# A change to a kernel

A Trainium2 kernel in raw Bass. Each change is traced through the code before it is run; then its result is given, and at the end why.

## The inputs

The reference program's inputs, by name, type and shape:

~~~text
L0_attn_x: float32 [8, 512, 128]
L0_attn_w_in: float32 [128, 128]
L0_attn_log_lambda: float32 [128]
L0_attn_w_out: float32 [128, 128]
L0_attn_D_skip: float32 [128]
L0_attn_ln1_g: float32 [128]
L0_attn_ln1_b: float32 [128]
L0_attn_ln2_g: float32 [128]
L0_attn_ln2_b: float32 [128]
L0_attn_w1: float32 [256, 128]
L0_attn_b1: float32 [256]
L0_attn_w2: float32 [128, 256]
L0_attn_b2: float32 [128]
L0_ffn_router_w: float32 [8, 128]
L0_ffn_w1: float32 [8, 256, 128]
L0_ffn_w2: float32 [8, 128, 256]
L1_attn_Wq: float32 [128, 128]
L1_attn_Wk: float32 [128, 128]
L1_attn_Wv: float32 [128, 128]
L1_attn_Wo: float32 [128, 128]
L1_ffn_gate_w: float32 [128, 8]
L1_ffn_bias: float32 [8]
L1_ffn_up_w: float32 [8, 128, 512]
L1_ffn_up_b: float32 [8, 512]
L1_ffn_down_w: float32 [8, 512, 128]
L1_ffn_down_b: float32 [8, 128]
L1_ffn_sw_up: float32 [128, 512]
L1_ffn_sb_up: float32 [512]
L1_ffn_sw_down: float32 [512, 128]
L1_ffn_sb_down: float32 [128]
~~~

## The kernel

This version passes the check below. Parts that the changes do not touch are left out, as marked.

~~~python
import concourse.bass as bass
from concourse import mybir
from contextlib import ExitStack
# ... lines 4 to 9 stand in the diff
P = 128
B, T = 8, 512
TB = T // P
NT = B * TB
E = 8
F0 = 2
# ... lines 16 to 21 stand in the diff
NEG = -1e30
BIG = 3e38
VEC = ['L0_attn_log_lambda', 'L0_attn_D_skip', 'L0_attn_ln1_g', 'L0_attn_ln1_b', 'L0_attn_ln2_g',
       'L0_attn_ln2_b', 'L0_attn_b1', 'L1_ffn_sb_up']
LAM, DSK, G1, B1V, G2, B2V, HB, SBU = 0, 1, 2, 3, 4, 5, 6, 8
# ... lines 27 to 29 left out
def hold(eng, sem, count):
    eng.wait_ge(sem, count)
    if not isinstance(count, int):
        eng.sem_inc(hold.pace[eng.engine])
def setup(nc, s, A, sem, sb):
# ... lines 35 to 37 left out
    uprow = sb("uprow", [E * F1, P])
    rtrow = sb("rtrow", [E, P])
    brow = sb("brow", [1, 2 * P + E])
# ... lines 41 to 46 stand in the diff
    w_in = sem("w_in")
    cst, cst2, chain, lam_in, lam_r, win_r = (sem(n) for n in ("cst", "cst2", "chain_setup", "lam_in", "lam_r", "win_r"))
    turned, evac_a, evac_v = sem("turned"), sem("evac_a"), sem("evac_v")
# ... lines 50 to 55 left out
    jobs.append([(nat[:, k, :], P) for k in (4, 5, 8, 9)] + [s.m2T[:, :]])
    jobs.append([(nat[:, k, :], P) for k in (6, 7)] + [wq_t[:, :, :].rearrange("p k d -> p (k d)")])
    jobs.append([(win[:, :], P)] + [s.winT[:, :]])
# ... lines 59 to 70 stand in the diff
            sp.dma_start(nat[:, 1, :], A['L0_attn_w_out']).then_inc(w_in, 16)
            sp.dma_start(nat[:, 2:4, :], A['L0_attn_w1'].rearrange("(c p) d -> p c d", p=P)).then_inc(w_in, 16)
            sp.dma_start(nat[:, 4:6, :], A['L0_attn_w2'].rearrange("p (c d) -> p c d", c=2)).then_inc(w_in, 16)
            for k, name in enumerate(['L1_attn_Wq', 'L1_attn_Wk', 'L1_attn_Wv', 'L1_attn_Wo']):
                sp.dma_start(nat[:, 6 + k, :], A[name]).then_inc(w_in, 16)
            sp.dma_start(rtrow[:, :], A['L0_ffn_router_w']).then_inc(w_in, 16)
            sp.dma_start(brow[:, 0:P], A['L0_attn_b2'].rearrange("(a n) -> a n", a=1)).then_inc(w_in, 16)
            sp.dma_start(brow[:, 2 * P:2 * P + E], A['L1_ffn_bias'].rearrange("(a n) -> a n", a=1)).then_inc(w_in, 16)
# ... lines 79 to 85 stand in the diff
            sp.dma_start(stage[:, 2 * E:4 * E, :].rearrange("p (e c) f -> p e (c f)", e=E),
# ... lines 87 to 92 stand in the diff
            pool.memset(s.ident[:, :], 0.0).then_inc(cst, 1)
# ... lines 94 to 100 stand in the diff
            pool.affine_select(out=s.later[:, :], in_=s.later[:, :], compare_op=ALU.is_ge, fill=NEG, base=0,
                               pattern=[[-1, P]], channel_multiplier=1).then_inc(cst, 1)
            pool.affine_select(out=s.laterT[:, :], in_=s.laterT[:, :], compare_op=ALU.is_ge, fill=NEG, base=0,
                               pattern=[[1, P]], channel_multiplier=-1).then_inc(cst, 1)
            for e in range(E):
                pool.memset(s.rev[:, e:e + 1], float(E - e)).then_inc(cst, 1)
            pool.memset(s.eps1[:, :], EPS).then_inc(cst, 1)
            pool.memset(s.eps2[:, :], EPS * EPS).then_inc(cst, 1)
# ... lines 109 to 121 stand in the diff
            act.activation(lamc[:, 0:1], s.vec[:, LAM:LAM + 1], ACT.Sigmoid).then_inc(lam_in, 1)
            for g in range(0, len(jobs), 2):
                act.wait_ge(turned, 5 + g + 1)
                w = P * (len(jobs[g]) - 1)
                act.copy(jobs[g][-1], s.ps[:, (g % 4) * 512:(g % 4) * 512 + w]).then_inc(evac_a, 1)
        @block.vector
        def _(dve):
# ... lines 129 to 133 left out
            bank = lambda k, w: s.ps[:, k * 512:k * 512 + w]
# ... lines 135 to 157 left out
        def _(pe):
# ... lines 159 to 167 left out
            pe.matmul(at(7, P, 2 * P), one[:, :], one[:, :], start=True, stop=True).then_inc(turned, 1)
            for r in range(3):
                m = pe.matmul(at(4, 64 + r, 65 + r), sel[:, r, :], one[:, 0:1], start=True, stop=True)
            m.then_inc(turned, 1)
            for g, job in enumerate(jobs):
                if g >= 4:
                    pe.wait_ge(*((evac_a, (g - 4) // 2 + 1) if g % 2 == 0 else (evac_v, 5 + (g - 4) // 2 + 1)))
                if g == len(jobs) - 1:
                    pe.wait_ge(win_r, 1)
# ... lines 177 to 210 stand in the diff
    two = range(2)
    u0 = [sb(f"u0{k}", [P, TB, P]) for k in two]
    n1 = [sb(f"n1{k}", [P, TB, P]) for k in two]
# ... lines 214 to 219 left out
    mu = [sb(f"mu{k}", [P, TB]) for k in two]
# ... lines 221 to 225 left out
     h_turned, h_ready, hid_ready, hm_ready, mlp_ready, x_done, x1b_ready) = (sem(n) for n in names)
    chain = sem("chain_lru")
    psT = [s.ps[:, 512 * k:512 * k + 512] for k in (0, 1)]
    psU = [s.ps[:, 512 * k:512 * k + 512] for k in (2, 3)]
    psX = [s.ps[:, 512 * k:512 * k + 512] for k in (4, 5)]
    flat = lambda t: t[:, :, :].rearrange("p j d -> p (j d)")
    KCH = 12
    with nc.Block() as block:
        @block.vector
        def _(dve):
            with dve.Fori(0, B // 2) as i:
                n = [0]
                def link(ins):
                    n[0] += 1
                    ins.then_inc(chain, 1)
                def settle():
                    hold(dve, chain, KCH * i + n[0])
                for k in two:
                    tiles = bass.ds(2 * TB * i + TB * k, TB)
# ... lines 245 to 277 left out
                for k in two:
# ... lines 279 to 282 left out
                    xs = s.X[:, bass.ds(2 * TB * i + TB * k, TB), :]
# ... lines 284 to 287 left out
        def _(pool):
            with pool.Fori(0, B // 2) as i:
                for k in two:
                    hold(pool, n2_ready, 2 * i + (k + 1))
                    pool.tensor_tensor(x1[k][:, :, :], x1[k][:, :, :], s.b2row[:, :, :], ALU.add).then_inc(x1b_ready, 1)
        @block.scalar
        def _(act):
# ... lines 295 to 312 left out
        def _(pe):
# ... lines 314 to 346 left out
def normalise(dve, s, nb, mu, r, i, chain, count):
    tiles = bass.ds(TB * i, TB)
    dve.tensor_copy(mu[:, :], s.mv[:, tiles, 0])
    dve.tensor_copy(r[:, :], s.rstd[:, tiles])
    dve.tensor_copy(nb[:, :, :], s.X[:, tiles, :]).then_inc(chain, 1)
    hold(dve, chain, count)
    for j in range(TB):
# ... lines 354 to 374 stand in the diff
                    hold(dve, logit_ready, b + 1)
                    dve.tensor_copy(s.L[:, bass.ds(TB * b, TB), :], psL[k]).then_inc(logit_read, 1)
            dve.wait_ge(logit_read, B)
            n = [B]
            def link(ins):
                n[0] += 1
                ins.then_inc(chain, 1)
                dve.wait_ge(chain, n[0])
            wide = [P, NT, E]
            rev = s.rev[:, :].unsqueeze(1).broadcast_to(wide)
            bc = lambda t: t.unsqueeze(2).broadcast_to(wide)
# ... lines 386 to 388 left out
            for top, hot in ((s.top[:, 0, :], s.hot[:, 0, :, :]), (s.top[:, 1, :], s.hot[:, 1, :, :])):
                link(dve.tensor_reduce(top, s.L[:, :, :], AX.X, ALU.max))
                link(dve.tensor_tensor(hot, s.L[:, :, :], bc(top), ALU.is_equal))
                link(dve.tensor_tensor(hot, hot, rev, ALU.mult))
# ... lines 393 to 398 stand in the diff
                link(dve.tensor_scalar(s.gt[:, :], s.top[:, 1, :], 1.0, None, ALU.add))
                link(dve.reciprocal(s.top[:, 0, :], s.gt[:, :]))
                link(dve.tensor_tensor(s.top[:, 1, :], s.top[:, 1, :], s.top[:, 0, :], ALU.mult))
            else:
                dve.nop().then_inc(exp_in, 1)
                dve.wait_ge(exp_ready, 1)
                link(dve.tensor_tensor(s.gt[:, :], s.top[:, 0, :], s.top[:, 1, :], ALU.add))
# ... lines 406 to 439 stand in the diff
                    m.then_inc(turned, 1)
                for k in two:
                    pe.wait_ge(xs_ready, 2 * i + (k + 1))
# ... lines 443 to 574 stand in the diff
             "mc_ready", "mt_ps", "q2_ready", "st_ready", "p_ready", "pv_ready", "o_ready", "ot_ps", "a_ready",
             "at_ps", "af_ready", "wo_ps", "x_done", "misc_free")
    q = {n: sem(n + "t") for n in names}
    chain = sem("chain_t")
    zeroed = sem("zeroed")
# ... lines 580 to 588 left out
    bank = lambda k: s.ps[:, 512 * k:512 * k + 512]
# ... lines 590 to 594 left out
    def place(u):
        heads, tiles = units[u]
# ... lines 597 to 608 left out
    with nc.Block() as block:
        @block.sync
        def _(sp):
            sp.wait_ge(zeroed, 4)
            with sp.Fori(0, B) as b:
                hold(sp, q["q_ready"], NPJ * b + NPJ)
                for g in range(HG):
                    sp.dma_start(KZ[SLAB * g:SLAB * g + SLAB, g:H:HG, :].bitcast(F32),
                                 Kd[SLAB * g:SLAB * g + SLAB, :, :].bitcast(F32))\
                      .then_inc(q["kz_in"], 16)
                hold(sp, q["kz_in"], 16 * HG * b + 16 * HG)
        @block.vector
        def _(dve):
            dve.sem_inc(q["s_read"], 2)
            dve.wait_ge(zeroed, 4)
            NL = 2 + 2 * G
            with dve.Fori(0, B) as b:
                n = [0]
                def link(ins):
                    n[0] += 1
                    ins.then_inc(chain, 1)
                    hold(dve, chain, NL * b + n[0])
                tiles = bass.ds(TB * b, TB)
# ... lines 632 to 671 left out
                def outputs(gg):
                    hold(dve, q["pv_ready"], G * b + (gg + 1))
                    dve.tensor_copy(OT[:, :], PV).then_inc(q["o_ready"], 1)
                    hold(dve, q["ot_ps"], G * b + (gg + 1))
                    v = MISC.rearrange("p (t g c) -> p t g c", t=TB, g=HG)
                    link(dve.reciprocal(s.rd[:, :, :], v[:, :, :, DH]))
                    dst = AT[:, :, HG * DH * gg:HG * DH * gg + HG * DH].rearrange("p t (g d) -> p t g d", d=DH)
                    dve.tensor_tensor(dst, v[:, :, :, 0:DH], s.rd[:, :, :].unsqueeze(3).broadcast_to([P, TB, HG, DH]), ALU.mult)\
                       .then_inc(q["a_ready"], 1)
# ... lines 681 to 718 left out
        def _(pool):
            pool.memset(KZ[:, :, :].bitcast(F32), 0.0).then_inc(zeroed, 1)
            pool.memset(Vz[:, :, :, :], 0.0).then_inc(zeroed, 1)
            pool.memset(Mc[:, :, :], 0.0).then_inc(zeroed, 1)
            pool.wait_ge(zeroed, 3)
            pool.memset(Vz[:, :, :, DH:DH + 1], 1.0).then_inc(zeroed, 1)
        @block.tensor
        def _(pe):
            with pe.Fori(0, B) as b:
# ... lines 728 to 770 left out
                def values(gg):
# ... lines 772 to 774 left out
                    for kt in range(TB):
                        for g in range(HG):
                            c, col = where[g, kt]
# ... lines 778 to 780 left out
                def turn(gg):
                    pe.wait_ge(q["o_ready"], G * b + (gg + 1))
                    if gg + 1 < G:
                        pe.wait_ge(q["q2_ready"], G * b + (gg + 2))
                    for t in range(TB):
                        w = pe.transpose(MISC[:, t * P:t * P + P], OT[:, t * P:t * P + P], s.ident[:, :])
                    w.then_inc(q["ot_ps"], 1)
# ... lines 788 to 817 left out
def build(nc, A, out):
    with ExitStack() as ctx:
        def allocator(stack):
            return lambda name, shape, dt=F32: stack.enter_context(nc.sbuf_tensor(name, shape, dt))
        def sem(name):
            return ctx.enter_context(nc.semaphore(name))
        sb = allocator(ctx)
        hold.pace = {e.engine: sem(f"pace_{n}") for n, e in
                     (("dve", nc.vector), ("act", nc.scalar), ("pool", nc.gpsimd), ("sp", nc.sync))}
        def phase(fn, *args, buffers=True):
            with ExitStack() as own:
                fn(nc, s, *args, sem, *([allocator(own)] if buffers else []))
        s = Shared()
        s.ps = ctx.enter_context(nc.psum_tensor("ps", [P, 8 * 512], F32))
        s.X = sb("X", [P, NT, P])
        s.x_in = (s.X[:, :, :], ctx.enter_context(nc.semaphore("x_in")))
        s.ident, s.identb = sb("ident", [P, P]), sb("identb", [P, P], BF16)
        s.later, s.laterT = sb("later", [P, P], BF16), sb("laterT", [P, P], BF16)
        s.rev, s.eps1, s.eps2 = sb("rev", [P, E]), sb("eps1", [P, 1]), sb("eps2", [P, 1])
        s.junk = sb("junk", [P, 1])
# ... lines 838 to 843 stand in the diff
        s.swup, s.swdn = sb("swup", [P, F1 * P]), sb("swdn", [P, F1, P])
        s.st, s.mvt, s.mv = sb("st", [P, TB, 6]), sb("mvt", [P, TB, 2]), sb("mv", [P, NT, 2])
        s.std, s.std2, s.rstd, s.rr = (sb(n, [P, NT]) for n in ("std", "std2", "rstd", "rr"))
        s.mu, s.r = [sb(f"muc{k}", [P, TB]) for k in range(2)], [sb(f"rc{k}", [P, TB]) for k in range(2)]
        s.rd = sb("rd", [P, TB, HG])
        s.nb, s.xs = [sb(f"nb{k}", [P, TB, P]) for k in range(2)], [sb(f"xs{k}", [P, T]) for k in range(2)]
        s.b2row = s.bcast[:, 0:P].unsqueeze(1).broadcast_to([P, TB, P])
# ... lines 851 to 864 stand in the diff
            with ExitStack() as own:
                setup(nc, s, A, sem, allocator(own))
# ... lines 867 to 869 left out
            ffn(0)
        phase(stats_c, buffers=False)
# ... lines 872 to 899 stand in the diff
    import numpy as _np
    import concourse.bacc as _bacc
# ... lines 902 to 905 left out
    for name in _INS:
        a = _np.ascontiguousarray(inputs[name])
        arrays[f"in_{name}_dram"] = a
        args[name] = nc.dram_tensor(f"in_{name}_dram", a.shape, _mybir.dt.from_np(a.dtype), kind="ExternalInput").ap()
# ... lines 910 to 913 left out
~~~

## The check

Each version is built for the chip and then run in the instruction-level simulator with its race detector on. The run must end, and the outputs must be finite and agree with the reference within bounds. A version can fail by a data race, a semaphore race, a deadlock, NaN or inf, wrong values, a read of memory that it has not written, or a refusal by the build. The simulator fills memory that was never written with NaN and refuses most reads of bytes that still belong to an earlier tile. The race detector takes semaphore waits and drains, with what follows from them, as order. Queue order serves between TensorE's matmuls and transposes, except in the row-tile case below; on another engine it does not order a compute instruction's write after an earlier compute instruction's read, whatever the distance. It also counts as data races, when nothing orders them, two engines on one PSUM bank and 32-partition quadrant, reads included; two matmuls from different row tiles of one tiling mode into one bank and quadrant; and two Pool instructions in which different Q7 cores both read or both write the same 16 partitions, the cores being counted from each operand's start partition. A wait on an engine's compute instruction covers its earlier compute instructions. Most reads of SBUF or PSUM bytes last written under another tensor's name are refused, padding included.

## Change 1, to the kernel above

~~~diff
--- before.py
+++ after.py
@@ -4,6 +4,7 @@
 F32 = mybir.dt.float32
 F32R = mybir.dt.float32r
 BF16 = mybir.dt.bfloat16
+I32 = mybir.dt.int32
 ALU = mybir.AluOpType
 ACT = mybir.ActivationFunctionType
 AX = mybir.AxisListType
@@ -16,6 +17,9 @@
 F1 = 4
 H, DH = 16, 8
 HG = 4
+NG = 2
+GT = NT // NG
+GS = -(-(2 * GT + E - 1) // 8) * 8
 G = H // HG
 SLAB = P // HG
 EPS = 1e-5
@@ -41,6 +45,7 @@
     sel = sb("sel", [1, 3, P])
     one = sb("one", [1, P])
     lamc = sb("lamc", [P, 2])
+    zero = sb("zero", [P, P])
     win = sb("win", [P, P])
     wq_t = sb("wq_t", [P, 2, P])
     x_in = s.x_in
@@ -59,12 +64,10 @@
     with nc.Block() as block:
         @block.sync
         def _(sp):
-            n = 0
             for k, name in enumerate(VEC):
                 r = [0, 1, 2, 3, 4, 5, 6, 8][k]
                 a = A[name].rearrange("(c p) -> c p", p=P)
                 sp.dma_start(vrow[r:r + a.shape[0], :], a).then_inc(w_in, 16)
-                n += 1
             sp.dma_start(x_in[0], A['L0_attn_x'].rearrange("b (j p) d -> p (b j) d", p=P)).then_inc(x_in[1], 16)
             sp.dma_start(uprow[:, :], A['L1_ffn_up_b'].rearrange("e (c p) -> (e c) p", p=P)).then_inc(w_in, 16)
             sp.dma_start(nat[:, 0, :], A['L0_attn_w_in']).then_inc(w_in, 16)
@@ -79,7 +82,6 @@
             sp.dma_start(s.down9[0:E, :], A['L1_ffn_down_b']).then_inc(w_in, 16)
             sp.dma_start(s.down9[E:E + 1, :], A['L1_ffn_sb_down'].rearrange("(a n) -> a n", a=1)).then_inc(w_in, 16)
             sp.dma_start(s.gateW[:, :], A['L1_ffn_gate_w']).then_inc(w_in, 16)
-            n += 14
             sp.dma_start(s.swup[:, :], A['L1_ffn_sw_up']).then_inc(w_in, 16)
             sp.dma_start(s.swdn[:, :, :], A['L1_ffn_sw_down'].rearrange("(c p) d -> p c d", p=P)).then_inc(w_in, 16)
             sp.dma_start(stage[:, 0:2 * E, :], A['L0_ffn_w1'].rearrange("e (c p) d -> p (e c) d", p=P)).then_inc(w_in, 16)
@@ -87,6 +89,9 @@
                          A['L0_ffn_w2'].rearrange("e p f -> p e f")).then_inc(w_in, 16)
             sp.dma_start(s.up[:, :, :], A['L1_ffn_up_w'].rearrange("e p f -> p e f")).then_inc(w_in, 16)
             sp.dma_start(s.down[:, :, :], A['L1_ffn_down_w'].rearrange("e (c p) d -> p (e c) d", p=P)).then_inc(w_in, 16)
+            sp.wait_ge(cst, 7)
+            sp.dma_start(s.xslots.rearrange("(n p) d -> p n d", p=P), zero[:, :].unsqueeze(1).broadcast_to([P, NG * GS, P]))\
+              .then_inc(s.zeroed, 16)
         loads = len(VEC) + 14 + 1 + 6
         @block.gpsimd
         def _(pool):
@@ -94,7 +99,16 @@
             pool.memset(s.identb[:, :], 0.0).then_inc(cst, 1)
             pool.memset(s.later[:, :], 0.0).then_inc(cst, 1)
             pool.memset(s.laterT[:, :], 0.0).then_inc(cst, 1)
-            pool.wait_ge(cst, 4)
+            pool.memset(s.before[:, :], 1.0).then_inc(cst, 1)
+            pool.memset(zero[:, :], 0.0).then_inc(cst, 1)
+            pool.memset(s.keep[:, :], 1.0).then_inc(cst, 1)
+            pool.wait_ge(cst, 7)
+            pool.affine_select(out=s.before[:, :], in_=s.before[:, :], compare_op=ALU.is_gt, fill=0.0, base=0,
+                               pattern=[[1, P]], channel_multiplier=-1).then_inc(cst, 1)
+            pool.memset(s.keep[:, 0:NG * E * GT:GT], 0.0).then_inc(cst, 1)
+            pool.memset(s.keep[:, NG * E * GT:NG * E * GT + NG * E:E], 0.0).then_inc(cst, 1)
+            pool.memset(s.onesb[:, :], 1.0).then_inc(cst, 1)
+            pool.iota(s.tileno[:, :], pattern=[[1, GS]], base=0, channel_multiplier=0, allow_small_or_imprecise_dtypes=True).then_inc(cst, 1)
             for m in (s.ident, s.identb):
                 pool.affine_select(out=m[:, :], in_=m[:, :], compare_op=ALU.not_equal, fill=1.0, base=0,
                                    pattern=[[-1, P]], channel_multiplier=1).then_inc(cst, 1)
@@ -109,13 +123,13 @@
             pool.memset(one[:, :], 1.0).then_inc(cst, 1)
             pool.memset(sel[:, :, :], 0.0).then_inc(cst, 1)
             pool.memset(s.qkT[:, :, :, :], 0.0).then_inc(cst, 1)
-            pool.wait_ge(cst, 8 + E + 5)
+            pool.wait_ge(cst, 16 + E + 5)
             selv = sel[:, :, :].rearrange("p r (g c) -> p r g c", g=HG)
             pool.memset(selv[:, 0, :, DH:2 * DH], -1.0).then_inc(cst2, 1)
             pool.memset(selv[:, 1, :, 2 * DH:3 * DH], -1.0).then_inc(cst2, 1)
             pool.memset(selv[:, 1, :, 3 * DH:3 * DH + 2], 1.0).then_inc(cst2, 1)
             pool.memset(selv[:, 2, :, 3 * DH:3 * DH + 2], 1.0).then_inc(cst2, 1)
-        NC1 = 8 + E + 5
+        NC1 = 16 + E + 5
         @block.scalar
         def _(act):
             act.wait_ge(evac_v, 2)
@@ -177,34 +191,35 @@
                 for k, (src, rows) in enumerate(job[:-1]):
                     m = pe.transpose(at(g % 4, k * P, k * P + P), src, s.ident[:, :])
                 m.then_inc(turned, 1)
-def token_stats(nc, s, sem, tag):
-    st_ready, mv_ready, std_ready, done = (sem(n + tag) for n in ("st", "mv", "std", "rs"))
+def token_stats(nc, s, k):
+    st_ready, mv_ready, std_ready, done = s.stats_sems
+    stds = k + (k > 0)
     with nc.Block() as block:
         @block.vector
         def _(dve):
-            if tag == "a":
+            if k == 0:
                 dve.wait_ge(s.x_in[1], 16)
             with dve.Fori(0, B) as i:
                 for j in range(TB):
                     m = dve.bn_stats(s.st[:, j, :], s.X[:, bass.ds(TB * i + j, 1), :])
                 m.then_inc(st_ready, 1)
-                hold(dve, st_ready, i + 1)
+                hold(dve, st_ready, i + (B * k + 1))
                 for j in range(TB):
                     m = dve.bn_aggr(s.mvt[:, j, :], s.st[:, j, :])
                 m.then_inc(mv_ready, 1)
-                hold(dve, mv_ready, 2 * i + 1)
+                hold(dve, mv_ready, 2 * i + (2 * B * k + 1))
                 dve.tensor_copy(s.mv[:, bass.ds(TB * i, TB), :], s.mvt[:, :, :]).then_inc(mv_ready, 1)
-            dve.wait_ge(std_ready, 1)
+            dve.wait_ge(std_ready, stds + 1)
             dve.reciprocal(s.rstd[:, :], s.std[:, :]).then_inc(done, 1)
-            if tag == "a":
+            if k == 0:
                 dve.wait_ge(std_ready, 2)
                 dve.reciprocal(s.rr[:, :], s.std2[:, :]).then_inc(done, 1)
-            dve.wait_ge(done, 1 + (tag == "a"))
+            dve.wait_ge(done, stds + 1 + (k == 0))
         @block.scalar
         def _(act):
-            act.wait_ge(mv_ready, 2 * B)
+            act.wait_ge(mv_ready, 2 * B * (k + 1))
             act.activation(s.std[:, :], s.mv[:, :, 1], ACT.Sqrt, bias=s.eps1[:, :]).then_inc(std_ready, 1)
-            if tag == "a":
+            if k == 0:
                 act.activation(s.std2[:, :], s.mv[:, :, 1], ACT.Sqrt, bias=s.eps2[:, :], scale=1.0 + EPS)\
                    .then_inc(std_ready, 1)
 def lru_block(nc, s, sem, sb):
@@ -354,21 +369,24 @@
         m = dve.tensor_scalar(nb[:, j, :], nb[:, j, :], mu[:, j:j + 1], r[:, j:j + 1], ALU.subtract, ALU.mult)
     return m
 def route(nc, s, sem, layer):
-    tag = '_' + str(layer)
-    (nb_ready, turned, xs_ready, logit_ready, logit_read, xf_done, chain, exp_in, exp_ready, gates) = (
-        sem(n + tag) for n in ("nb_ready", "turned", "xs_ready", "logit_ready", "logit_read", "xf_done", "chain",
-                               "exp_in", "exp_ready", "gates"))
+    tag = "_" + str(layer)
+    (nb_ready, turned, xs_ready, xn_ready, logit_ready, logit_read, xf_done, chain, exp_in, exp_ready, mb_ready,
+     rank_ps) = (
+        sem(n + tag) for n in ("nb_ready", "turned", "xs_ready", "xn_ready", "logit_ready", "logit_read", "xf_done",
+                               "chain", "exp_in", "exp_ready", "mb_ready", "rank_ps"))
     nb, xs = s.nb, s.xs
     W = s.rT if layer == 0 else s.gateW
     two = range(2)
     psT = [s.ps[:, 512 * k:512 * k + 512] for k in two]
     psL = [s.ps[:, 512 * (2 + k):512 * (2 + k) + TB * E].rearrange("p (j e) -> p j e", e=E) for k in two]
+    psR, psC = s.ps[:, 4 * 512:4 * 512 + NT * E], s.ps[:, 5 * 512:5 * 512 + NT * E]
     with nc.Block() as block:
         @block.vector
         def _(dve):
             with dve.Fori(0, B // 2) as i:
                 for k in two:
                     b = 2 * i + k
+                    hold(dve, xn_ready, b + 1)
                     normalise(dve, s, nb[k], s.mu[k], s.r[k], b, chain, b + 1).then_inc(nb_ready, 1)
                 for k in two:
                     b = 2 * i + k
@@ -393,6 +411,9 @@
                 link(dve.tensor_reduce(s.gt[:, :], hot, AX.X, ALU.max))
                 link(dve.tensor_tensor(hot, hot, bc(s.gt[:, :]), ALU.is_equal))
                 link(dve.scalar_tensor_tensor(s.L[:, :, :], hot, -BIG, s.L[:, :, :], ALU.mult, ALU.add))
+            by_group = lambda t: t.rearrange("p (g j) e -> p g j e", g=NG)
+            Mb = s.Mb[:, :, :, :].rearrange("p g e j -> p g j e")
+            dve.tensor_tensor(Mb, by_group(s.hot[:, 0, :, :]), by_group(s.hot[:, 1, :, :]), ALU.add).then_inc(mb_ready, 1)
             if layer == 0:
                 dve.tensor_tensor(s.top[:, 1, :], s.top[:, 1, :], s.top[:, 0, :], ALU.subtract).then_inc(exp_in, 1)
                 dve.wait_ge(exp_ready, 1)
@@ -406,34 +427,68 @@
                 link(dve.tensor_scalar(s.gt[:, :], s.gt[:, :], 1e-6, None, ALU.add))
                 link(dve.reciprocal(s.gt[:, :], s.gt[:, :]))
                 link(dve.tensor_tensor(s.top[:, :, :], s.top[:, :, :], s.gt[:, :].unsqueeze(1).broadcast_to([P, 2, NT]), ALU.mult))
+                for k in two:
+                    link(dve.tensor_tensor(s.wg[:, k, :, :], s.hot[:, k, :, :], bc(s.top[:, k, :]), ALU.mult))
+                dve.wait_ge(xf_done, B + 2)
+                link(dve.tensor_tensor(s.gate9[:, :, 0:E], s.wg[:, 0, :, :], s.wg[:, 1, :, :], ALU.add))
+            dve.wait_ge(rank_ps, 1)
+            GE = NG * E
+            C = s.C[:, :, :]
+            flatC = C.rearrange("p a j -> p (a j)")
+            link(dve.tensor_tensor_scan(flatC, s.keep[:, 0:GE * GT], psC, 0.0, ALU.mult, ALU.add))
+            link(dve.tensor_copy(s.tot[:, :], C[:, :, GT - 1]))
+            link(dve.tensor_tensor(flatC, flatC, psC, ALU.subtract))
+            link(dve.tensor_tensor(flatC, flatC, psR, ALU.add))
+            link(dve.tensor_scalar(s.toti[:, :], s.tot[:, :], float(P - 1), None, ALU.add))
+            link(dve.tensor_scalar(s.toti[:, :], s.toti[:, :], 7, None, ALU.arith_shift_right))
+            link(dve.tensor_copy(s.tot[:, :], s.toti[:, :]))
+            link(dve.tensor_tensor_scan(s.ends[:, :], s.keep[:, GE * GT:GE * GT + GE], s.tot[:, :], 0.0, ALU.mult, ALU.add))
+            link(dve.tensor_tensor(s.tot[:, :], s.ends[:, :], s.tot[:, :], ALU.subtract))
+            link(dve.tensor_scalar(s.tot[:, :], s.tot[:, :], float(P), None, ALU.mult))
+            for g in range(1, NG):
+                link(dve.tensor_scalar(s.tot[:, E * g:E * g + E], s.tot[:, E * g:E * g + E], float(g * GS * P), None, ALU.add))
+            link(dve.tensor_tensor(C, C, s.tot[:, :].unsqueeze(2).broadcast_to([P, GE, GT]), ALU.add))
+            pos = C.rearrange("p (g e) j -> p g j e", g=NG)
             for k in two:
-                link(dve.tensor_tensor(s.hot[:, k, :, :], s.hot[:, k, :, :], bc(s.top[:, k, :]), ALU.mult))
-            dve.wait_ge(xf_done, B + 2)
-            link(dve.tensor_tensor(s.gate9[:, :, 0:E], s.hot[:, 0, :, :], s.hot[:, 1, :, :], ALU.add))
+                hot = by_group(s.hot[:, k, :, :])
+                link(dve.tensor_tensor(hot, hot, pos, ALU.mult))
+                link(dve.tensor_reduce(s.gt[:, :], s.hot[:, k, :, :], AX.X, ALU.add))
+                link(dve.tensor_copy(s.slot[:, k, :], s.gt[:, :]))
+            for g in range(NG):
+                cmp = s.cmp[0:1, :, :]
+                link(dve.tensor_tensor(cmp, s.tileno[0:1, :].unsqueeze(2).broadcast_to([1, GS, E]),
+                                       s.ends[0:1, E * g:E * g + E].unsqueeze(1).broadcast_to([1, GS, E]), ALU.is_ge))
+                link(dve.tensor_reduce(s.tef[0:1, GS * g:GS * g + GS], cmp, AX.X, ALU.add))
+            link(dve.tensor_scalar(s.te[0:1, :], s.tef[0:1, :], float(E - 1), None, ALU.min))
         @block.scalar
         def _(act):
+            act.sem_inc(xn_ready, 2)
             with act.Fori(0, B // 2) as i:
                 for k in two:
-                    hold(act, turned, 2 * i + (k + 1))
+                    b = 2 * i + k
+                    hold(act, nb_ready, b + 1)
+                    act.activation(s.XN[:, bass.ds(TB * b, TB), :], nb[k][:, :, :], ACT.Identity).then_inc(xn_ready, 1)
+                    hold(act, turned, b + 1)
                     act.activation(xs[k][:, :], psT[k], ACT.Identity).then_inc(xs_ready, 1)
             act.wait_ge(exp_in, 1)
-            act.activation(s.top[:, 0:2, :] if layer else s.top[:, 1, :], s.top[:, 0:2, :] if layer else s.top[:, 1, :],
-                           ACT.Sigmoid if layer else ACT.Exp).then_inc(exp_ready, 1)
+            top = s.top[:, 0:2, :] if layer else s.top[:, 1, :]
+            act.activation(top, top, ACT.Sigmoid if layer else ACT.Exp).then_inc(exp_ready, 1)
         @block.gpsimd
         def _(pool):
             pool.sem_inc(xf_done, 2)
-            pool.memset(s.gate9[:, :, :], 1.0)
-            with pool.Fori(0, B // 2) as i:
-                for k in two:
-                    hold(pool, xs_ready, 2 * i + (k + 1))
-                    pool.tensor_copy(s.xf[:, bass.ds(T * (2 * i + k), T)], xs[k][:, :]).then_inc(xf_done, 1)
-            pool.wait_ge(xf_done, B + 2)
+            if layer == 1:
+                pool.memset(s.gate9[:, :, :], 1.0)
+                with pool.Fori(0, B // 2) as i:
+                    for k in two:
+                        hold(pool, xs_ready, 2 * i + (k + 1))
+                        pool.tensor_copy(s.xf[:, bass.ds(T * (2 * i + k), T)], xs[k][:, :]).then_inc(xf_done, 1)
+                pool.wait_ge(xf_done, B + 2)
         @block.tensor
         def _(pe):
             with pe.Fori(0, B // 2) as i:
                 for k in two:
                     pe.wait_ge(nb_ready, 2 * i + (k + 1))
-                    if k == 0:
+                    if k == 0 and layer == 1:
                         pe.wait_ge(xf_done, 2 * i + 2)
                     for j in range(TB):
                         m = pe.transpose(psT[k][:, j * P:j * P + P], nb[k][:, j, :], s.ident[:, :])
@@ -443,132 +498,235 @@
                     for j in range(TB):
                         m = pe.matmul(psL[k][:, j, :], xs[k][:, j * P:j * P + P], W[:, :], start=True, stop=True)
                     m.then_inc(logit_ready, 1)
-def experts(nc, s, sem, layer):
+            pe.wait_ge(mb_ready, 1)
+            Mb = s.Mb[:, :, :, :].rearrange("p g e j -> p (g e j)")
+            pe.matmul(psR, s.before[:, :], Mb, start=True, stop=True)
+            pe.matmul(psC, s.onesb[:, :], Mb, start=True, stop=True).then_inc(rank_ps, 1)
+def experts(nc, s, sem, layer, out=None):
     tag = "x" + str(layer)
-    (hid_ready, gelu_done, y_ready, y_read, chain, gt_in, gt_ready, gT_ready) = (
-        sem(n + tag) for n in ("hid_ready", "gelu_done", "y_ready", "y_read", "chain", "gt_in", "gt_ready", "gT_ready"))
+    def sems(name, count):
+        return [sem(f"{name}{k}{tag}") for k in range(count)]
+    BT = 2 * TB
+    GB = GS // BT
+    BODIES = NG * GB
+    GD = GT // TB
     two = range(2)
+    scattered, x_load, w_load, stored, gathered = (sems("scattered", NG), sems("x_load", 2), sems("w_load", BT),
+                                                   sems("stored", 2), sems("gathered", GD))
+    (x_turned, xT_ready, hid_ready, gelu_done, y_ready, yb_ready, combined, chain) = (
+        sem(n + tag) for n in ("x_turned", "xT_ready", "hid_ready", "gelu_done", "y_ready", "yb_ready", "combined", "chain"))
+    if layer == 1:
+        gb_ready, gT_ps, gT_ready, sh_ready, sg_done, sy_ready, sy_read, x_done, x_out = (
+            sem(n + tag) for n in ("gb_ready", "gT_ps", "gT_ready", "sh_ready", "sg_done", "sy_ready", "sy_read", "x_done", "x_out"))
     NC = F0 if layer == 0 else F1
-    NE = E + layer
-    hb = s.hb
     bank = lambda k: s.ps[:, 512 * k:512 * k + 512]
-    psY = [bank(4), bank(5)]
-    psG, psB = s.ps[0:E + 1, 512 * 6:512 * 7], bank(7)
-    def up(e, c):
-        if layer == 0:
-            return s.w1T[:, e, c * P:c * P + P]
-        return s.up[:, e, c * P:c * P + P] if e < E else s.swup[:, c * P:c * P + P]
-    def down(e, c):
-        if layer == 0:
-            return s.w2T[:, e * F0 + c, :]
-        return s.down[:, e * F1 + c, :] if e < E else s.swdn[:, c, :]
-    NP = NC // 2
+    psT, psY, psH = [bank(0), bank(1)], [bank(2), bank(3)], [bank(4), bank(5)]
+    psG, psS = s.ps[0:E + 1, 512 * 6:512 * 7], bank(7)
+    W1 = s.w1T if layer == 0 else s.up
+    W2 = s.w2T if layer == 0 else s.down
+    xrows = s.xslots.rearrange("(n p) d -> p n d", p=P)
+    yrows = s.yslots.rearrange("(n p) d -> p n d", p=P)
+    xt, xT, wst, hb, yb, YG = s.xt, s.xT, s.wst, s.hb, s.yb, s.YG
+    flat = lambda t: t.rearrange("p j d -> p (j d)")
+    def expert(eng, i, t):
+        return eng.value_load(s.te[0:1, bass.ds(BT * i + t, 1)], min_val=0, max_val=E - 1)
     with nc.Block() as block:
-        @block.tensor
-        def _(pe):
-            pe.sem_inc(y_ready, 1)
-            with pe.Fori(0, B) as b:
-                x = s.xf[:, bass.ds(T * b, T)]
-                if layer == 1:
-                    pe.wait_ge(gt_in, b + 1)
-                    for j in range(TB):
-                        m = pe.transpose(psG[:, j * P:j * P + P], s.gb[:, j, :], s.ident[:, :])
-                    m.then_inc(gt_ready, 1)
-                def second(e):
-                    pe.wait_ge(gelu_done, NE * NP * b + (NP * (e + 1) + 2))
-                    pe.wait_ge(y_read, NE * b + max(e + 1, 2))
-                    for j in range(TB):
-                        for c in range(NC):
-                            m = pe.matmul(psY[e % 2][:, j * P:j * P + P], hb[e % 2][:, c, j * P:j * P + P], down(e, c),
-                                          start=(c == 0), stop=(c == NC - 1))
-                    m.then_inc(y_ready, 1)
-                for e in range(NE):
-                    for q in range(NP):
-                        n = NP * e + q
-                        pe.wait_ge(gelu_done, NE * NP * b + (n + 1))
-                        for c in two:
-                            m = pe.matmul(bank(2 * (n % 2) + c), up(e, 2 * q + c), x, start=True, stop=True)
-                        m.then_inc(hid_ready, 1)
-                    if e >= 1:
-                        second(e - 1)
-                second(NE - 1)
-                if layer == 1:
-                    pe.wait_ge(gT_ready, b + 1)
-                    for j in range(TB):
-                        m = pe.matmul(psB[:, j * P:j * P + P], s.gT[:, j * P:j * P + P], s.down9[:, :], start=True, stop=True)
-                    m.then_inc(y_ready, 1)
+        @block.sync
+        def _(sp):
+            def loads(i):
+                for r in two:
+                    hold(sp, x_turned, 2 * i + (r + 1))
+                    sp.dma_start(xt[r][:, :, :], xrows[:, bass.ds(BT * i + TB * r, TB), :]).then_inc(x_load[r], 16)
+                    for t in range(TB * r, TB * r + TB):
+                        hold(sp, hid_ready, BT * i + (t + 1))
+                        e = expert(sp, i, t)
+                        sp.dma_start(wst[t][:, :], W1[:, bass.ds(e, 1), :].rearrange("p e f -> p (e f)"))\
+                          .then_inc(w_load[t], 16)
+            def stores(i):
+                for r in two:
+                    hold(sp, yb_ready, 2 * i + (r + 3))
+                    sp.dma_start(yrows[:, bass.ds(BT * i + TB * r, TB), :], yb[r][:, :, :]).then_inc(stored[r], 16)
+            for g in range(NG):
+                sp.wait_ge(scattered[g], 16 * 2 * GT)
+                loads(g * GB)
+                if g > 0:
+                    stores(g * GB - 1)
+                with sp.Fori(g * GB, g * GB + GB - 1) as i:
+                    loads(i + 1)
+                    stores(i)
+            stores(BODIES - 1)
+            if layer == 1:
+                for b in range(B):
+                    sp.wait_ge(x_done, b + 1)
+                    sp.dma_start(out[b].rearrange("(j p) d -> p j d", p=P), s.X[:, TB * b:TB * b + TB, :]).then_inc(x_out, 16)
+                sp.wait_ge(x_out, 16 * B)
+            for r in two:
+                sp.wait_ge(stored[r], 16 * BODIES)
+        @block.gpsimd
+        def _(pool):
+            if layer == 0:
+                pool.wait_ge(s.zeroed, 16)
+            for j in range(NT):
+                for k in two:
+                    pool.indirect_dma_start(out=s.xslots[:, :], out_offset=bass.IndirectOffsetOnAxis(ap=s.slot[:, k, j:j + 1], axis=0),
+                                            in_=s.XN[:, j, :], in_offset=None).then_inc(scattered[j // GT], 16)
+            for g in range(NG):
+                for r in two:
+                    pool.wait_ge(stored[r], 16 * GB * (g + 1))
+                for b in range(GD):
+                    if g > 0:
+                        pool.wait_ge(combined, GD * (g - 1) + b + 1)
+                    for j in range(TB):
+                        for k in two:
+                            pool.indirect_dma_start(out=YG[:, TB * b + j, k, :], out_offset=None, in_=s.yslots[:, :],
+                                                    in_offset=bass.IndirectOffsetOnAxis(
+                                                        ap=s.slot[:, k, GT * g + TB * b + j:GT * g + TB * b + j + 1], axis=0))\
+                                .then_inc(gathered[b], 16)
         @block.scalar
         def _(act):
             act.sem_inc(gelu_done, 2)
-            with act.Fori(0, B) as b:
-                for e in range(NE):
-                    for q in range(NP):
-                        n = NP * e + q
-                        hold(act, hid_ready, NE * NP * b + (n + 1))
-                        if q == 0:
-                            hold(act, y_ready, (NE + layer) * b + max(e, 1))
-                        if layer == 0:
-                            m = act.activation(hb[e % 2][:, 2 * q:2 * q + 2, :], s.ps[:, 1024 * (n % 2):1024 * (n % 2) + 1024],
-                                               ACT.Gelu)
-                        else:
-                            for c in two:
-                                col = e * F1 + 2 * q + c
-                                bias = s.upb[:, col:col + 1] if e < E else s.vec[:, SBU + 2 * q + c:SBU + 2 * q + c + 1]
-                                m = act.activation(hb[e % 2][:, 2 * q + c, :], bank(2 * (n % 2) + c), ACT.Gelu, bias=bias)
-                        m.then_inc(gelu_done, 1)
+            if layer == 1:
+                act.sem_inc(sg_done, 2)
+                with act.Fori(0, B) as b:
+                    for c in range(NC):
+                        hold(act, sh_ready, NC * b + (c + 1))
+                        if c == 0:
+                            hold(act, sy_ready, b + 1)
+                        act.activation(s.hs[:, c, :], psH[c % 2], ACT.Gelu, bias=s.vec[:, SBU + c:SBU + c + 1]).then_inc(sg_done, 1)
+            with act.Fori(0, BODIES) as i:
+                for t in range(BT):
+                    if layer == 1:
+                        e = expert(act, i, t)
+                    hold(act, hid_ready, BT * i + (t + 1 + BT))
+                    hold(act, y_ready, BT * i + (t + 1))
+                    if layer == 0:
+                        m = act.activation(hb[t % 2][:, 0:NC * P], psH[t % 2][:, 0:NC * P], ACT.Gelu)
+                    else:
+                        for c in range(NC):
+                            m = act.activation(hb[t % 2][:, c * P:c * P + P], psH[t % 2][:, c * P:c * P + P], ACT.Gelu,
+                                               bias=s.upb[:, bass.ds(e * NC + c, 1)])
+                    m.then_inc(gelu_done, 1)
         @block.vector
         def _(dve):
-            dve.sem_inc(y_read, 2)
-            NL = 7 if layer else 2
-            with dve.Fori(0, B) as b:
-                tiles = bass.ds(TB * b, TB)
-                n = [0]
-                def link(ins):
-                    n[0] += 1
-                    ins.then_inc(chain, 1)
-                def settle():
-                    hold(dve, chain, NL * b + n[0])
-                m = dve.tensor_copy(s.gb[:, :, :], s.gate9[:, tiles, :])
+            dve.sem_inc(yb_ready, 2)
+            if layer == 1:
+                with dve.Fori(0, B) as b:
+                    tiles = bass.ds(TB * b, TB)
+                    dve.tensor_copy(s.gb[:, :, :], s.gate9[:, tiles, :]).then_inc(gb_ready, 1)
+                    hold(dve, gT_ps, b + 1)
+                    dve.tensor_copy(s.gT[:, :], psG).then_inc(gT_ready, 1)
+                    hold(dve, sy_ready, b + 2)
+                    dve.tensor_copy(s.SH[:, tiles, :], psS.rearrange("p (j d) -> p j d", j=TB)).then_inc(sy_read, 1)
+            def turned(i, r):
+                hold(dve, x_turned, 2 * i + (r + 3))
+                dve.tensor_copy(xT[r][:, :], psT[r]).then_inc(xT_ready, 1)
+            def outputs(i, r):
+                hold(dve, y_ready, BT * i + (TB * r + TB + 2))
+                hold(dve, stored[r], 16 * i) if not isinstance(i, int) else (dve.wait_ge(stored[r], 16 * i) if i else None)
+                dve.tensor_copy(flat(yb[r][:, :, :]), psY[r]).then_inc(yb_ready, 1)
+            for r in two:
+                turned(0, r)
+            def body(i, more):
+                outputs(i, 0)
+                if more:
+                    turned(i + 1, 0)
+                    turned(i + 1, 1)
+                outputs(i, 1)
+            body(0, True)
+            with dve.Fori(1, BODIES - 1) as i:
+                body(i, True)
+            body(BODIES - 1, False)
+            n = [0]
+            def link(ins):
+                n[0] += 1
+                ins.then_inc(chain, 1)
+                dve.wait_ge(chain, n[0])
+            for b in range(B):
+                g, w = b // GD, b % GD
+                dve.wait_ge(gathered[w], 16 * 2 * TB * (g + 1))
+                rows = YG[:, TB * w:TB * w + TB, :, :]
+                gates = s.top[:, :, TB * b:TB * b + TB].rearrange("p k t -> p t k").unsqueeze(3).broadcast_to([P, TB, 2, P])
+                link(dve.tensor_tensor(rows, rows, gates, ALU.mult))
+                xs = s.X[:, TB * b:TB * b + TB, :]
+                acc = s.acc[:, :, :]
+                dve.tensor_tensor(acc, rows[:, :, 0, :], rows[:, :, 1, :], ALU.add).then_inc(combined, 1)
+                dve.wait_ge(combined, b + 1)
                 if layer == 1:
-                    m.then_inc(gt_in, 1)
-                    hold(dve, gt_ready, b + 1)
-                    dve.tensor_copy(s.gT[:, :], psG).then_inc(gT_ready, 1)
-                    hold(dve, gT_ready, b + 1)
+                    link(dve.tensor_tensor(acc, acc, s.SH[:, TB * b:TB * b + TB, :], ALU.add))
+                    link(dve.tensor_scalar(acc, acc, 0.1, None, ALU.mult))
+                    link(dve.tensor_reduce(s.mu[0][:, :], acc, AX.X, ALU.max, apply_absolute_value=True))
+                    link(dve.tensor_scalar(s.mu[0][:, :], s.mu[0][:, :], 1e-6, None, ALU.add))
+                    link(dve.reciprocal(s.mu[0][:, :], s.mu[0][:, :]))
+                    link(dve.tensor_tensor(acc, acc, s.mu[0][:, :].unsqueeze(2).broadcast_to([P, TB, P]), ALU.mult))
+                    dve.tensor_tensor(xs, xs, acc, ALU.add).then_inc(x_done, 1)
+                    dve.wait_ge(x_done, b + 1)
                 else:
-                    link(m)
-                    settle()
-                for e in range(NE):
-                    hold(dve, y_ready, (NE + layer) * b + (e + 2))
-                    if e >= 1:
-                        hold(dve, y_read, 2 + NE * b + e)
-                    for j in range(TB):
-                        if e == 0:
-                            m = dve.tensor_scalar(s.acc[:, j, :], psY[0][:, j * P:j * P + P], s.gb[:, j, e:e + 1], None, ALU.mult)
-                        else:
-                            m = dve.scalar_tensor_tensor(s.acc[:, j, :], psY[e % 2][:, j * P:j * P + P], s.gb[:, j, e:e + 1],
-                                                         s.acc[:, j, :], ALU.mult, ALU.add)
-                    m.then_inc(y_read, 1)
-                hold(dve, y_read, 2 + NE * b + NE)
-                acc = s.acc[:, :, :]
-                if layer == 1:
-                    hold(dve, y_ready, (NE + 1) * b + (NE + 2))
-                    link(dve.tensor_tensor(s.acc[:, :, :].rearrange("p j d -> p (j d)"), psB,
-                                           s.acc[:, :, :].rearrange("p j d -> p (j d)"), ALU.add))
-                    settle()
-                    link(dve.tensor_scalar(acc, acc, 0.1, None, ALU.mult))
-                    settle()
-                    link(dve.tensor_reduce(s.mu[0][:, :], acc, AX.X, ALU.max, apply_absolute_value=True))
-                    settle()
-                    link(dve.tensor_scalar(s.mu[0][:, :], s.mu[0][:, :], 1e-6, None, ALU.add))
-                    settle()
-                    link(dve.reciprocal(s.mu[0][:, :], s.mu[0][:, :]))
-                    settle()
-                    link(dve.tensor_tensor(acc, acc, s.mu[0][:, :].unsqueeze(2).broadcast_to([P, TB, P]), ALU.mult))
-                    settle()
-                xs = s.X[:, tiles, :]
-                link(dve.tensor_tensor(xs, xs, acc, ALU.add))
-                settle()
-                assert n[0] == NL, (n, NL)
+                    link(dve.tensor_tensor(xs, xs, acc, ALU.add))
+        @block.tensor
+        def _(pe):
+            pe.sem_inc(x_turned, 2)
+            pe.sem_inc(hid_ready, BT)
+            pe.sem_inc(y_ready, 2)
+            if layer == 1:
+                pe.sem_inc(sy_ready, 1)
+                with pe.Fori(0, B) as b:
+                    x = s.xf[:, bass.ds(T * b, T)]
+                    for c in range(NC):
+                        pe.wait_ge(sg_done, NC * b + (c + 1))
+                        pe.matmul(psH[c % 2], s.swup[:, c * P:c * P + P], x, start=True, stop=True).then_inc(sh_ready, 1)
+                    pe.wait_ge(gb_ready, b + 1)
+                    for j in range(TB):
+                        m = pe.transpose(psG[:, j * P:j * P + P], s.gb[:, j, :], s.ident[:, :])
+                    m.then_inc(gT_ps, 1)
+                    pe.wait_ge(gT_ready, b + 1)
+                    pe.wait_ge(sg_done, NC * b + (NC + 2))
+                    for j in range(TB):
+                        o = psS[:, j * P:j * P + P]
+                        for c in range(NC):
+                            pe.matmul(o, s.hs[:, c, j * P:j * P + P], s.swdn[:, c, :], start=(c == 0), stop=False)
+                        m = pe.matmul(o, s.gT[:, j * P:j * P + P], s.down9[:, :], start=False, stop=True)
+                    m.then_inc(sy_ready, 1)
+            def turn(i, r):
+                pe.wait_ge(x_load[r], 16 * i + 16)
+                for j in range(TB):
+                    m = pe.transpose(psT[r][:, j * P:j * P + P], xt[r][:, j, :], s.ident[:, :])
+                m.then_inc(x_turned, 1)
+            def first(i, t):
+                r = t // TB
+                pe.wait_ge(w_load[t], 16 * i + 16)
+                if t % TB == 0:
+                    pe.wait_ge(xT_ready, 2 * i + (r + 1))
+                pe.wait_ge(gelu_done, BT * i + (t + 1))
+                for c in range(NC):
+                    m = pe.matmul(psH[t % 2][:, c * P:c * P + P], wst[t][:, c * P:c * P + P],
+                                  xT[r][:, (t % TB) * P:(t % TB) * P + P], start=True, stop=True)
+                m.then_inc(hid_ready, 1)
+            def second(i, t):
+                r = t // TB
+                e = expert(pe, i, t)
+                pe.wait_ge(gelu_done, BT * i + (t + 3))
+                if t % TB == 0:
+                    pe.wait_ge(yb_ready, 2 * i + (r + 1))
+                for c in range(NC):
+                    m = pe.matmul(psY[r][:, (t % TB) * P:(t % TB) * P + P], hb[t % 2][:, c * P:c * P + P],
+                                  W2[:, bass.ds(e * NC + c, 1), :].rearrange("p e d -> p (e d)"),
+                                  start=(c == 0), stop=(c == NC - 1))
+                m.then_inc(y_ready, 1)
+            def body(i, more):
+                for t in range(BT):
+                    first(i, t)
+                    if t >= 1:
+                        second(i, t - 1)
+                    if t == TB and more:
+                        turn(i + 1, 0)
+                if more:
+                    turn(i + 1, 1)
+                second(i, BT - 1)
+            turn(0, 0)
+            turn(0, 1)
+            with pe.Fori(0, BODIES - 1) as i:
+                body(i, True)
+            body(BODIES - 1, False)
 def attention(nc, s, sem, sb):
     NCH = 5 * HG // 2
     names = ("nb_ready", "turned", "xs_ready", "q_ps", "qh_ready", "q_ready", "v_ps", "v_ready", "kz_in", "s_ready", "s_read",
@@ -838,6 +996,12 @@
         s.vec, s.upb, s.rT, s.gateW = sb("vec", [P, NVEC]), sb("upb", [P, E * F1]), sb("rT", [P, E]), sb("gateW", [P, E])
         s.bcast, s.sgn, s.lam = sb("bcast", [P, 2 * P + E]), sb("sgn", [P, 3]), sb("lam", [P, T])
         s.dskip, s.winT, s.m1T, s.m2T = sb("dskip", [P, P]), sb("winT", [P, P]), sb("m1T", [P, 3 * P]), sb("m2T", [P, 4 * P])
+        s.before, s.onesb = sb("before", [P, P], BF16), sb("onesb", [P, P], BF16)
+        s.keep, s.tileno = sb("keep", [P, NG * E * GT + NG * E]), sb("tileno", [1, GS])
+        s.xslots = nc.dram_tensor("xslots", (NG * GS * P, P), F32, kind="Internal").ap()
+        s.yslots = nc.dram_tensor("yslots", (NG * GS * P, P), F32, kind="Internal").ap()
+        s.zeroed = sem("slots_zeroed")
+        s.stats_sems = [sem(f"stats_{n}") for n in ("st", "mv", "std", "done")]
         s.qkT = sb("qkT", [P, 2, G, P])
         s.down9 = sb("down9", [E + 1, P])
         s.up, s.down = sb("up", [P, E, F1 * P]), sb("down", [P, E * F1, P])
@@ -851,14 +1015,30 @@
         def ffn(layer):
             with ExitStack() as own:
                 fs = allocator(own)
-                s.xf = fs(f"xf{layer}", [P, B * T])
+                s.XN = fs(f"XN{layer}", [P, NT, P])
+                if layer == 1:
+                    s.xf = fs("xf", [P, B * T])
+                    s.SH = fs("SH", [P, NT, P])
+                    s.hs = fs("hs", [P, F1, T])
+                    s.wg = fs("wg", [P, 2, NT, E])
                 s.L, s.hot = fs(f"L{layer}", [P, NT, E]), fs(f"hot{layer}", [P, 2, NT, E])
                 s.top, s.gt = fs(f"top{layer}", [P, 2, NT]), fs(f"gt{layer}", [P, NT])
                 s.gate9, s.gb = fs(f"gate9{layer}", [P, NT, E + 1]), fs(f"gb{layer}", [P, TB, E + 1])
                 s.gT, s.acc = fs(f"gT{layer}", [E + 1, T]), fs(f"acc{layer}", [P, TB, P])
-                s.hb = [fs(f"hb{layer}{k}", [P, F1, T]) for k in range(2)]
+                s.slot, s.te = fs(f"slot{layer}", [P, 2, NT], I32), fs(f"te{layer}", [1, NG * GS], I32)
+                s.tef, s.cmp = fs(f"tef{layer}", [1, NG * GS]), fs(f"cmp{layer}", [1, GS, E])
+                s.Mb = fs(f"Mb{layer}", [P, NG, E, GT], BF16)
+                s.C, s.tot, s.ends = fs(f"C{layer}", [P, NG * E, GT]), fs(f"tot{layer}", [P, NG * E]), fs(f"ends{layer}", [P, NG * E])
+                s.toti = fs(f"toti{layer}", [P, NG * E], I32)
+                NC = F1 if layer else F0
+                s.xt = [fs(f"xt{layer}{k}", [P, TB, P]) for k in range(2)]
+                s.xT = [fs(f"xT{layer}{k}", [P, T]) for k in range(2)]
+                s.wst = [fs(f"wst{layer}{k}", [P, NC * P]) for k in range(2 * TB)]
+                s.hb = [fs(f"hb{layer}{k}", [P, NC * P]) for k in range(2)]
+                s.yb = [fs(f"yb{layer}{k}", [P, TB, P]) for k in range(2)]
+                s.YG = fs(f"YG{layer}", [P, GT, 2, P])
                 phase(route_layer[layer], buffers=False)
-                phase(experts_layer[layer], buffers=False)
+                phase(experts_layer[layer], *([out] if layer else []), buffers=False)
         with ExitStack() as early:
             es = allocator(early)
             s.w1T, s.w2T = es("w1T", [P, E, F0 * P]), es("w2T", [P, E * F0, P])
@@ -872,28 +1052,22 @@
         phase(attention)
         phase(stats_d, buffers=False)
         ffn(1)
-        stored = sem("stored")
-        with nc.Block() as block:
-            @block.sync
-            def _(sp):
-                sp.dma_start(out.rearrange("b (j p) d -> p (b j) d", p=P), s.X[:, :, :]).then_inc(stored, 16)
-                sp.wait_ge(stored, 16)
 def stats_a(nc, s, sem):
-    token_stats(nc, s, sem, "a")
+    token_stats(nc, s, 0)
 def stats_b(nc, s, sem):
-    token_stats(nc, s, sem, "b")
+    token_stats(nc, s, 1)
 def stats_c(nc, s, sem):
-    token_stats(nc, s, sem, "c")
+    token_stats(nc, s, 2)
 def stats_d(nc, s, sem):
-    token_stats(nc, s, sem, "d")
+    token_stats(nc, s, 3)
 def route0(nc, s, sem):
     route(nc, s, sem, 0)
 def route1(nc, s, sem):
     route(nc, s, sem, 1)
 def experts0(nc, s, sem):
     experts(nc, s, sem, 0)
-def experts1(nc, s, sem):
-    experts(nc, s, sem, 1)
+def experts1(nc, s, out, sem):
+    experts(nc, s, sem, 1, out)
 route_layer, experts_layer = (route0, route1), (experts0, experts1)
 _INS = ['L0_attn_x', 'L0_attn_w_in', 'L0_attn_log_lambda', 'L0_attn_w_out', 'L0_attn_D_skip', 'L0_attn_ln1_g', 'L0_attn_ln1_b', 'L0_attn_ln2_g', 'L0_attn_ln2_b', 'L0_attn_w1', 'L0_attn_b1', 'L0_attn_w2', 'L0_attn_b2', 'L0_ffn_router_w', 'L0_ffn_w1', 'L0_ffn_w2', 'L1_attn_Wq', 'L1_attn_Wk', 'L1_attn_Wv', 'L1_attn_Wo', 'L1_ffn_gate_w', 'L1_ffn_bias', 'L1_ffn_up_w', 'L1_ffn_up_b', 'L1_ffn_down_w', 'L1_ffn_down_b', 'L1_ffn_sw_up', 'L1_ffn_sb_up', 'L1_ffn_sw_down', 'L1_ffn_sb_down']
 def kernel(**inputs):
~~~

### Trace

**Step 1, the diff in order.**
- Constants: I32; NG=2, GT=32/2=16, GS=ceil(39/8)*8=40.
- Setup: new tensor `zero` [P,P] from setup's `sb`. A last SP DMA fills `s.xslots` from it and increments `s.zeroed`. Pool gains `before`, `keep`, `onesb`, `tileno`, and the `cst` totals move.
- `token_stats`: four shared semaphores, with counts offset by k.
- `route`: XN written by act; `xn_ready`, `mb_ready`, `rank_ps`; banks 4 and 5; slot and tile tables.
- `experts`: rewritten with scatter, slot tiles, dynamic weights, gather and combine.
- `build`: new tensors and the DRAM slot tensors; the final store moves into experts1.

**Step 2, cst counts.** The memsets of ident, identb, later, laterT, before, zero and keep give 7, which equals `pool.wait_ge(cst, 7)`. After it come before-select, two keep memsets, onesb and iota (5), four selects, E revs, and eps1, eps2, one, sel, qkT. The total is 7+5+4+E+5 = 16+E+5, equal to both new constants. SP's wait for 7 can only be met by the first seven, since later increments sit behind Pool's own wait.

**Step 3, the zeroing DMA.** The source is `zero[:, :]`, allocated with `sb("zero", ...)` and so owned by `setup(nc, s, A, sem, allocator(own))`. Question: who waits for that DMA before the bytes go to another tensor? The increment is `.then_inc(s.zeroed, 16)`. The only printed wait is `pool.wait_ge(s.zeroed, 16)` in experts of layer 0. In setup, the other loads count on `w_in` and this one does not. The Trainium skill's DMA page states that the ordering available is the full completion semaphore; issue from SP proves nothing. So when setup's stack closes, the read of `zero` may still be open: 80 tiles of 64 KiB, about 5 MB, issued last.

**Step 4, do later writes land on those bytes?** Setup's stack has nat (10 slots, 5120 B), stage (32 x 512 = 16384 B), vrow (512), uprow 512, rtrow 512, brow 1056, sel 1536, one 512 and lamc 8, if the hidden lines hold only the first three. `zero` then starts near byte 26152 of the freed area. `lru_block` allocates u0 and n1 (8192 B) and more pairs in left-out lines.
The layer 0 list is printed: XN 16384, L 1024, hot 2048, top 256, gt 128, gate9 1152, gb 144, gT 2048, acc 2048, slot 256, te 320, tef 320, so `cmp` covers about 26128 to 27408. Route writes `cmp` on DVE, and after it Mb, before the Pool wait for `zeroed`. Padding may shift this, but the lru tensors and then XN through C fill the whole neighbourhood. DVE or act therefore writes bytes that the DMA reads, with no wait between. A block end orders engines; no printed line makes it wait for a DMA, and the old final block needed its own `sp.wait_ge(stored, 16)`.

**Step 5, stats.** k=0 leaves std_ready at 2 and done at 2. k=1 has stds=2 and waits for 3 and 3; k=3 has stds=4 and waits for 5. mv reaches 2B(k+1). The counts agree.

**Step 6, route.** `xn_ready` starts at 2, so DVE at b=2 needs 3, which is the XN copy of b=0 that read nb[0]; b=7 needs 8, the copy of b=5. In layer 0 nobody waits for xf_done. The rank matrix keeps m-k>0, a strict prefix. The scan resets at every 16th column, then at 256 and 264. Per group 4096 rows need at most 32+7=39 tiles, under 40. Does `hot*pos` destroy gates? Layer 1 computes `wg` and `gate9` first, and layer 0 uses only `top`. The write of hot after the Mb read is ordered through mb_ready and rank_ps.

**Step 7, experts pipeline.** BT=8, GB=5, BODIES=10, GD=4. For body 1 on SP, x_turned>=3 and hid_ready>=9+t are met by turn(0,r) and first(0,t). first(i,t) needs gelu_done 8i+t+1, so t=2 needs the gelu of t=0, which frees psH[0]. The gelu of t=2 needs y_ready 3, second(0,0). DVE's turned(1,0) needs x_turned 5, which PE issues at t=4 after first(0,3); that frees xT[0]. PE's second(1,0) needs yb_ready 3, from outputs(0,0). second(1,4) needs 4, from outputs(0,1), whose y_ready 10 is second(0,7). At the last body stored is 144 before outputs(9,r), and stores(9) follows. No cycle appears.

**Step 8, shared DMA semaphores.** stored[r], x_load[r] and w_load[t] each have one DMA in flight. scattered[g] is awaited only at its full 512, and gathered[w] at 128 then 256, with the second set behind `combined`. Scatters of group 1 write rows from 5120 on while SP loads rows below; by actual rows these are disjoint. How the detector ranges an indirect access is not shown.

**Step 9, shared expert.** hs is reused after sy_ready b+1, psH after sg_done, gT after sy_ready b+2. psS is rewritten only after gT_ready b+1, which DVE reaches after its SH copy. Banks 6 and 7 are clean.

**Step 10, space and rules.** Layer 1 adds about 118 KiB to roughly 76 KiB persistent, some 13 KiB short of 208. Matmuls are at most 512 columns, Pool touches no PSUM, and Mb and its bf16 partners match.

**Step 11, forecast.** The pipeline counts close. The fault that stands is the lifetime of `zero`: its DMA read is unordered with the first later tensor written over it, most likely in `lru_block`, otherwise in route 0. The detector judges order rather than elapsed time, so a data race is the forecast. Doubt remains over the hidden lines and what a block's end waits for.

Verdict before the run: it fails with a data race (chance of passing: 35 in 100).

### Result

The version failed with a data race.

~~~text
RaceCondition: Single-core race (core 0)
WRITE(hm1) without proper synchronization with prior op READ(zero) that updates slots_zeroed to 16, but this WRITE only waited on slots_zeroed >= 0. The prior op is SDMA packets on HWDGE queue of SP (qSPDynamicHW) engines 0,1,2,3,4,5,6,7,8,9,10,11,12,13,14,15 (#30 on engine 0).
Prior Instruction I-83 :  SP DMACopy wait:S[cst]>=7 out=[dt.float32@xslots_set:[[128, 128], [16384, 80], [1, 128]]] in=[dt.float32@zero_set:[[128, 128], [0, 80], [1, 128]]] queue=qSPDynamicHW mode=Copy oob_is_err=True cce_op=AluOpType.bypass single_packet=False ant_dge_precooked=True  update:S[slots_zeroed]+=16
Current Instruction I-596 : ACT Activation out=[dt.float32@hm1_set:[[1024, 128], [1, 512]]] in=[dt.float32@ps_set+1536:[[4096, 128], [1, 512]], dt.float32@vec_set+6:[[12, 128], [1, 1]], 1, 0] func=ActivationFunctionType.Relu 
~~~

## Trying a fix

Step 3 found it: `I-83`, the SP DMA reading `zero`, brings `slots_zeroed` to 16, and ACT's `I-596` writes `hm1` having waited only for 0. The repair here completes that read before setup's block ends, while `zero` still owns its bytes.

~~~diff
--- before.py
+++ after.py
@@ -93,4 +93,5 @@
             sp.dma_start(s.xslots.rearrange("(n p) d -> p n d", p=P), zero[:, :].unsqueeze(1).broadcast_to([P, NG * GS, P]))\
               .then_inc(s.zeroed, 16)
+            sp.wait_ge(s.zeroed, 16)
         loads = len(VEC) + 14 + 1 + 6
         @block.gpsimd
~~~

SP now reaches the end of setup's block only after all 16 increments, so engines ordered by that end come after the read of `zero`. The count is exact, no space is added, and Pool's later wait for 16 still holds. No cycle arises, since the DMA needs only the first seven `cst` increments. The larger risk is a fault hidden so far: indirect scatters into `xslots` beside loads, or the integer shift in `route`. Chance of passing: 56 in 100.

The patched version passed the check.

The run confirms that the added wait clears the race and that the shared `xslots` passes the check; it was not run on a chip. The patch cures the fault: the source read completes before setup's bytes pass on. It gives up the overlap of the zero fill with phases after setup. Pool's later `pool.wait_ge(s.zeroed, 16)` is already met when layer 0 reaches it.

## Why change 1 failed

The rule comes from the Trainium skill's DMA page: the full completion semaphore shows that a DMA has finished. Here, for this DMA issued from SP, the end of a block or of an allocation scope does not. Before the change setup had no `zero` and no DMA that read a scoped SBUF tensor this way; its printed SP DMAs were loads, so no such source read could outlive the scope.

On a chip an overlap is possible but not shown here: if it occurs, some slot rows could receive `hm1` data instead of zeros. Pool still waits before scattering, and used rows are overwritten, so the damage would stay in padding rows that no gather reads. Whether an output would change is unsettled and not run.

The trace in hindsight. Steps 3 and 4 decided it, and the message reports an overwrite by `hm1`, which the printed name `hm_ready` places in `lru_block`, as step 11 thought likely; the line that allocates `hm1` is left out.

Step 4, "Route writes `cmp` on DVE, and after it Mb", is false as an order of writes: `Mb` is written before `rank_ps` is awaited, and `cmp` after it. Step 3, "the other loads count on `w_in`", is false for one load: the DMA of `L0_attn_x` signals `x_in[1]`, which stats_a awaits. The point about `zero` does not depend on either.

The placement near byte 26152 rested on left-out lines; the sum itself recounts. The two runs together settle that the block's end does not cover this DMA by itself, and does once SP waits for it in the block. Step 8's doubt about indirect scatters into the shared `xslots` is answered as far as the check goes: the patched version keeps that form and passed.

To carry over. When a change adds a DMA whose source is a scoped SBUF tensor, find what orders that DMA's read (for this DMA issued from SP, a wait on its full semaphore) and check that it comes before the first write of any tensor that can reuse the bytes, not merely before the destination is used.
